# A change to a kernel

A Trainium2 kernel in Tile. Each change is traced through the code before it is run; then its result is given, and at the end why.

## The inputs

From the reference program:

~~~python
kernel_name = 'mk_gnn_resnorm_d1_gnn_r8_62d724'
~~~

The reference program's inputs, by name, type and shape:

~~~text
x: float32 [8192, 256]
src: int32 [131072]
dst: int32 [131072]
edge_attr_64: float32 [131072, 64]
L0_gnn_w_e: float32 [64, 256]
L0_gnn_b_e: float32 [256]
L0_gnn_w1: float32 [256, 256]
L0_gnn_b1: float32 [256]
L0_gnn_w2: float32 [256, 256]
L0_gnn_b2: float32 [256]
L0_gnn_bn1_g: float32 [256]
L0_gnn_bn1_b: float32 [256]
L0_gnn_in_w: float32 [768, 256]
L0_gnn_in_b: float32 [768]
L0_gnn_out_w: float32 [256, 256]
L0_gnn_out_b: float32 [256]
L0_gnn_bn2_g: float32 [256]
L0_gnn_bn2_b: float32 [256]
L0_gnn_m_w1: float32 [256, 512]
L0_gnn_m_b1: float32 [512]
L0_gnn_m_w2: float32 [512, 256]
L0_gnn_m_b2: float32 [256]
L0_gnn_bn3_g: float32 [256]
L0_gnn_bn3_b: float32 [256]
~~~

## The kernel

This version passes the check below.

~~~python
from contextlib import ExitStack
import concourse.bass as bass
import concourse.tile as tile
from concourse import mybir
from concourse.bass import ds
from concourse.masks import make_identity
from concourse._compat import with_exitstack
FP = mybir.dt.float32
I32 = mybir.dt.int32
AF = mybir.ActivationFunctionType
ALU = mybir.AluOpType
AX = mybir.AxisListType
PSUM = bass.MemoryType.PSUM
DRAM = bass.MemoryType.DRAM
PE = mybir.EngineType.PE
P = 128
N, C, E, ED, H, NPG = 8192, 256, 131072, 64, 4, 32
DH = C // H
KC = C // P
BE = 1024
NB = E // BE
NH = 4
WN = P // NH
TJ = BE // NH // P
TB = NH * TJ
QR = 32
EQ = P // QR
NPB = N // NB
WB = 160
WL = 48
CH = 512
NCH = N // CH
BPC = NB // NCH
TN = CH // P
GT = P // NPG
NX = 20
ND = 2
NV = 26
TAIL = 104
SPLIT = 122
AGG_ROWS = N + 2 * P
AHEAD = 10.0
LATE = 12.0
TAIL_LATE = 10.6
TE = 1
RS = 1.0 / (1.0 + 1e-5) ** 0.5
LN_EPS = 1e-5
REST = -1.0
PAUSE = -2.0
def slack(b):
    p = min(max(0.5, b / NB), (b + 1) / NB) if b < NB // 2 else max(min(0.5, (b + 1) / NB), b / NB)
    return min(WL, -8 * (-(2 + 2 * WL * (p * (1 - p)) ** 0.5) // 8))
SLACK = [int(slack(b)) for b in range(NB)]
def first_node(b):
    return b * NPB - SLACK[b]
def window(b):
    return NPB + 2 * SLACK[b]
VECS = ["b1", "b2", "bn1_g", "bn1_b", "in_b", "out_b", "bn2_g", "bn2_b", "m_b1", "m_b2", "bn3_g", "bn3_b"]
@with_exitstack
def gnn_kernel(ctx: ExitStack, tc: tile.TileContext, x, src, dst, edge_attr, w, out):
    nc = tc.nc
    const = ctx.enter_context(tc.tile_pool(name="const", bufs=1))
    dram = ctx.enter_context(tc.tile_pool(name="dram", bufs=1, space=DRAM))
    srcd = const.tile([P, ND * NH, TJ], I32, name="srcd")
    for b in range(ND):
        for m in range(EQ):
            (nc.sync, nc.scalar)[m % 2].dma_start(
                srcd[m * QR : (m + 1) * QR, b * NH : (b + 1) * NH, :],
                src[b * BE : (b + 1) * BE].rearrange("(g j r m) -> m r g j", j=TJ, r=QR, m=EQ)[m],
            )
    ident = const.tile([P, P], FP, name="ident")
    make_identity(nc, ident)
    iota_n = const.tile([P, WB], FP, name="iota_n")
    nc.gpsimd.iota(iota_n, pattern=[[1, WB]], base=0, channel_multiplier=0, allow_small_or_imprecise_dtypes=True)
    iota_p = const.tile([P, 1], FP, name="iota_p")
    nc.gpsimd.iota(iota_p, pattern=[[0, 1]], base=0, channel_multiplier=1, allow_small_or_imprecise_dtypes=True)
    eps_t = const.tile([P, 1], FP, name="eps_t")
    nc.vector.memset(eps_t, LN_EPS)
    sel = const.tile([P, P], FP, name="sel")
    nc.vector.memset(sel, 0.0)
    for h in range(2):
        nc.vector.memset(sel[h * ED : h * ED + 1, :], 1.0)
    xb = dram.tile([N, C], FP, name="xb")
    agg = dram.tile([AGG_ROWS, C], FP, name="agg")
    srci = const.tile([P, NB, TB], I32, name="srci")
    rel = const.tile([P, NB, TB], FP, name="rel")
    wrow = const.tile([P, NB], FP, name="wrow")
    width = const.tile([1, 1], I32, name="width")
    we = const.tile([P, C], FP, name="we")
    be = const.tile([P, C], FP, name="be")
    w1 = const.tile([P, KC, C], FP, name="w1")
    w2 = const.tile([P, KC, C], FP, name="w2")
    mw1 = const.tile([P, KC, 2 * C], FP, name="mw1")
    mw2 = const.tile([P, 2 * KC, C], FP, name="mw2")
    inT = const.tile([P, KC, 3 * C], FP, name="inT")
    outT = const.tile([P, KC, C], FP, name="outT")
    nrows = sum(w[v].shape[0] // P for v in VECS)
    vec = const.tile([P, nrows], FP, name="vec")
    col = {}
    r = 0
    for v in VECS:
        n = w[v].shape[0] // P
        col[v] = (r, n)
        r += n
    def v_(name, i=0, n=1):
        return vec[:, col[name][0] + i : col[name][0] + i + n]
    bd = const.tile([P, TN, H, GT, NPG], FP, name="bd")
    s1 = const.tile([P, KC], FP, name="s1")
    s2 = const.tile([P, KC], FP, name="s2")
    s3 = const.tile([P, KC], FP, name="s3")
    s12 = const.tile([P, KC], FP, name="s12")
    cA = const.tile([P, KC], FP, name="cA")
    c3 = const.tile([P, KC], FP, name="c3")
    diag = const.tile([P, KC, P], FP, name="diag")
    c3row = const.tile([P, C], FP, name="c3row")
    fast = ExitStack()
    epool = fast.enter_context(tc.tile_pool(name="edge", bufs=1))
    npool = fast.enter_context(tc.tile_pool(name="node", bufs=1))
    pps = fast.enter_context(tc.tile_pool(name="fast_ps", bufs=1, space=PSUM))
    def bank():
        return pps.tile([P, CH], FP, name="at", tag="at", bufs=3)
    def bank2():
        return pps.tile([P, 2, CH], FP, name="pe", tag="pe", bufs=2)
    xs_of, fetches, marks, mark_at = {}, [], [], [0.0, 0]
    def matmul(ps, *args, **kw):
        ins = nc.tensor.matmul(ps, *args, **kw).ins
        if marks and marks[-1][1] is ps.tensor:
            marks.pop()
        marks.append([mark_at[0], ps.tensor, ins])
    def begin(t, spread=0.0):
        new = marks[mark_at[1] :]
        for i, mark in enumerate(new):
            mark[0] += spread * (i + 1) / len(new)
        mark_at[:] = [t, len(marks)]
    def hold_fetches():
        i = 0
        for n, fetch in enumerate(fetches):
            if n:
                tc.add_manual_dep(
                    fetch, fetches[n - 1].name,
                    mybir.DependencyInfo(mybir.DependencyClass.NoSync, mybir.DependencyReason.DATA), reason="in order",
                )
            while i < len(marks) and marks[i][0] <= n * 1.254 - AHEAD:
                i += 1
            if i:
                tc.add_manual_dep(
                    fetch, marks[i - 1][2].name,
                    mybir.DependencyInfo(mybir.DependencyClass.Sync, mybir.DependencyReason.DATA), reason="hold",
                )
    def gather(b):
        xs = epool.tile([P, NH, TJ, C], FP, name="xs", tag="xs", bufs=4)
        for h in range(NH):
            for j in range(TJ):
                idx = srcd[:, b * NH + h, j : j + 1] if b < ND else srci[:, b, h * TJ + j : h * TJ + j + 1]
                fetches.append(
                    nc.gpsimd.indirect_dma_start(
                        out=xs[:, h, j, :],
                        out_offset=None,
                        in_=x if b < NX else xb[:, :],
                        in_offset=bass.IndirectOffsetOnAxis(ap=idx, axis=0),
                    ).ins
                )
        xs_of[b] = xs
    ea_of = {}
    def load_edges(b):
        ea = ea_of[b] = epool.tile([P, QR + NH * EQ * ED], FP, name="ea", tag="ea", bufs=2)
        for j in range(TJ):
            for i in range(ED // QR):
                p0, c0 = j * ED + i * QR, (1 - i) * QR
                nc.sync.dma_start(
                    ea[p0 : p0 + QR, c0 : c0 + NH * EQ * ED].rearrange("r (g d) -> r g d", g=NH),
                    edge_attr[b * BE : (b + 1) * BE, :].rearrange("(g j r m) d -> j r g (m d)", j=TJ, r=QR, m=EQ)[j],
                )
    gather(0)
    gather(1)
    eaT_of, spots = {}, []
    def between():
        for do in spots:
            do()
    def edge_transpose(b):
        ea = ea_of.pop(b)
        eaT = eaT_of[b] = epool.tile([P, NH * EQ, QR], FP, name="eaT", tag="eaT", bufs=2)
        nc.vector.transpose(eaT, ea[:, QR:].rearrange("p (g d) -> p g d", d=ED)[:, :, :QR])
    pe_of, msg_of, oh_of, pw_of, newest = {}, {}, {}, {}, {}
    def edge_products(b, pairs=range(0, NH, 2)):
        eaT = eaT_of[b].rearrange("p (h m) r -> p h (m r)", h=NH)
        for h in pairs:
            pe = bank2().rearrange("p i (u c) -> p i u c", u=2)
            half = [slice(i * ED, (i + 1) * ED) for i in range(2)]
            if b < NX:
                for i, rows in enumerate(half):
                    matmul(
                        pe[:, i], sel[rows, :], be[rows, None, :].to_broadcast([ED, 2, C]), start=True, stop=False, skip_group_check=True
                    )
            for u in range(2):
                for i, rows in enumerate(half):
                    matmul(
                        pe[:, i, u, :], eaT[rows, h + u], we[rows, :], start=(b >= NX), stop=True, skip_group_check=True
                    )
            pe_of[b, h] = pe
    def next_edges(b):
        if b < NB:
            edge_transpose(b)
        if b + 2 < NB:
            load_edges(b + 2)
    def edge_messages(b, pairs=range(0, NH, 2), of_pair=range(2)):
        xs = xs_of[b]
        if b not in msg_of:
            msg_of[b] = epool.tile([P, NH, TJ, C], FP, name="msg", tag="msg", bufs=3)
        msg = msg_of[b]
        n = 2 if b < NB - 1 else 1
        for h in pairs:
            pe = pe_of[b, h]
            for u in of_pair[::n]:
                hs = slice(h + u, h + u + n)
                for js in [slice(0, TJ)] if n == 2 or h + u < NH - 1 else [slice(j, j + 1) for j in range(TJ)]:
                    nc.vector.tensor_add(
                        msg[:, hs, js].rearrange("p u i c -> p i u c"), pe[:, js, u : u + n, :],
                        xs[:, hs, js].rearrange("p u i c -> p i u c"),
                    )
                    nc.scalar.activation(msg[:, hs, js], msg[:, hs, js], AF.Relu)
        between()
    def edge_hot(b):
        oh = oh_of[b] = epool.tile([P, TB, WN], FP, name="oh", tag="oh", bufs=2)
        for t0 in range(0, TB, TB // 2):
            ts = slice(t0, t0 + TB // 2)
            nc.vector.tensor_tensor(
                oh[:, ts],
                iota_n[:, None, :WN].to_broadcast([P, TB // 2, WN]),
                rel[:, b, ts, None].to_broadcast([P, TB // 2, WN]),
                ALU.is_equal,
            )
    def group_sums(pw, i, b, turns):
        for h, j in turns:
            matmul(
                pw[h * WN : (h + 1) * WN, i, :], oh_of[b][:, h * TJ + j, :], msg_of[b][:, h, j, :],
                start=(j == 0), stop=(j == TJ - 1), skip_group_check=True,
            )
    def some_sums(b, turns):
        if b not in pw_of:
            pw_of[b] = pps.tile([P, 2, C], FP, name="pw", tag="pw", bufs=1)
        group_sums(pw_of[b], 0, b, turns)
    def edge_sums(blocks):
        n = len(blocks)
        pw = pw_of.pop(blocks[0], None)
        if pw is None:
            pw = pps.tile([P, 2, C], FP, name="pw", tag="pw", bufs=1)
            for i, b in enumerate(blocks):
                group_sums(pw, i, b, [(h, j) for j in range(TJ) for h in range(NH)])
        ws = epool.tile([P, 2, C], FP, name="ws", tag="ws", bufs=2)
        newest["ws"] = nc.scalar.copy(ws[:, :n], pw[:, :n]).ins
        oh2 = epool.tile([P, 2, WB], FP, name="oh2", tag="oh2")
        for i, b in enumerate(blocks):
            wn = window(b)
            nc.vector.tensor_scalar(oh2[:, i, :wn], iota_n[:, :wn], wrow[:, b : b + 1], None, ALU.is_equal)
        return blocks, ws, oh2
    def edge_place(blocks, ws, oh2):
        l2 = pps.tile([P, KC, C], FP, name="l2", tag="pw", bufs=1)
        last = len(blocks) - 1
        n = first_node(blocks[0])
        for i, b in enumerate(blocks):
            at, wn = first_node(b) - n, window(b)
            for k in range(KC):
                matmul(
                    l2[:, k, at : at + wn], ws[:, i, k * P : (k + 1) * P], oh2[:, i, :wn],
                    start=(i == 0 and k == 0), stop=(i == last), skip_group_check=True,
                )
        end = max(first_node(b) + window(b) for b in blocks)
        for c in range(max(n, 0) // CH, (min(end, N) - 1) // CH + 1):
            assert chunk[c]["v"]
            a, z = max(n, c * CH), min(end, (c + 1) * CH)
            xT = chunk[c]["xT"][:, :, a - c * CH : z - c * CH]
            newest["xT"] = nc.vector.tensor_add(xT, l2[:, :, a - n : z - n], xT).ins
    chunk = [{} for _ in range(NCH)]
    stated = [True]
    def load_nodes(n0, st, pool):
        xn = st["xn"] = pool.tile([P, TN, C], FP, name="xn", tag="xn", bufs=4)
        nc.sync.dma_start(xn, x[ds(n0, CH), :].rearrange("(t p) c -> p t c", p=P))
    with tc.tile_pool(name="setup", bufs=1) as sp:
        srci_r = npool.tile([P, BE], I32, name="srci_r", tag="y")
        nc.sync.dma_start(srci_r, src.rearrange("(s e) -> s e", s=NB))
        load_edges(0)
        dsti_r = npool.tile([P, BE], I32, name="dsti_r", tag="h1")
        for h in range(2):
            nc.sync.dma_start(we[h * ED : (h + 1) * ED, :], w["w_e"])
        load_edges(1)
        nc.sync.dma_start(be, w["b_e"][None, :].to_broadcast([P, C]))
        nc.sync.dma_start(dsti_r, dst.rearrange("(s e) -> s e", s=NB))
        in_r = npool.tile([P, 3 * KC, C], FP, name="in_r", tag="m1")
        out_r = npool.tile([P, KC, C], FP, name="out_r", tag="vn")
        vec_r = npool.tile([nrows, P], FP, name="vec_r", tag="pr")
        for v in VECS:
            r, n = col[v]
            nc.sync.dma_start(vec_r[r : r + n, :], w[v].rearrange("(r p) -> r p", p=P))
        nc.sync.dma_start(in_r, w["in_w"].rearrange("(o p) c -> p o c", p=P))
        load_nodes(0, chunk[0], npool)
        nc.sync.dma_start(out_r, w["out_w"].rearrange("(o p) c -> p o c", p=P))
        load_nodes(CH, chunk[1], npool)
        srcf = npool.tile([P, NH * TJ, EQ, QR], FP, name="srcf", tag="zT")
        nc.vector.tensor_copy(srcf, srci_r.rearrange("s (t r m) -> s t m r", r=QR, m=EQ))
        for h in range(NH):
            ps = bank()[:, : TJ * NB].rearrange("p (j s) -> p j s", j=TJ)
            for j in range(TJ):
                nc.tensor.transpose(ps[:, j, :], srcf[:, h * TJ + j].rearrange("s m r -> s (m r)"), ident)
            nc.vector.tensor_copy(srci[:, :, h * TJ : (h + 1) * TJ].rearrange("p s j -> p j s"), ps)
        for b in range(2):
            edge_transpose(b)
            load_edges(b + 2)
        edge_products(0)
        next_edges(2)
        edge_messages(0)
        nc.vector.memset(bd, 0.0)
        def turned(rows, cols, no):
            for o in range(no):
                ps = bank()[:, : KC * P].rearrange("p (k n) -> p k n", k=KC)
                for k in range(KC):
                    nc.tensor.transpose(ps[:, k, :], rows[:, o, k * P : (k + 1) * P], ident)
                nc.scalar.copy(cols[:, :, o * P : (o + 1) * P], ps)
        turned(in_r, inT, 3 * KC)
        ps = bank()[:, :nrows]
        nc.tensor.transpose(ps, vec_r, ident[:nrows, :nrows])
        nc.vector.tensor_copy(vec, ps)
        for s, g in ((s1, "bn1_g"), (s2, "bn2_g"), (s3, "bn3_g")):
            nc.vector.tensor_scalar(s, v_(g, 0, KC), RS, None, ALU.mult)
        nc.vector.tensor_add(s12, s1, s2)
        t1 = sp.tile([P, KC], FP, name="t1")
        t2 = sp.tile([P, KC], FP, name="t2")
        nc.vector.tensor_mul(t1, s1, v_("b2", 0, KC))
        nc.vector.tensor_mul(t2, s2, v_("out_b", 0, KC))
        nc.vector.tensor_add(t1, t1, v_("bn1_b", 0, KC))
        nc.vector.tensor_add(t2, t2, v_("bn2_b", 0, KC))
        nc.vector.tensor_add(cA, t1, t2)
        t3 = sp.tile([P, KC], FP, name="t3")
        nc.vector.tensor_mul(t3, s3, v_("m_b2", 0, KC))
        nc.vector.tensor_add(c3, t3, v_("bn3_b", 0, KC))
        turned(out_r, outT, KC)
        dstf = npool.tile([P, NH * TJ, EQ, QR], FP, name="dstf", tag="oT")
        nc.vector.tensor_copy(dstf, dsti_r.rearrange("s (t r m) -> s t m r", r=QR, m=EQ))
        dst3 = dstf.rearrange("s (h j) m r -> s h (j m r)", j=TJ)
        lo = sp.tile([P, NH], FP, name="lo")
        hi = sp.tile([P, NH], FP, name="hi")
        nc.vector.tensor_reduce(lo, dst3, AX.X, ALU.min)
        nc.vector.tensor_reduce(hi, dst3, AX.X, ALU.max)
        for h in range(NH):
            nc.vector.tensor_scalar(dst3[:, h], dst3[:, h], lo[:, h : h + 1], None, ALU.subtract)
        for h in range(NH):
            ps = bank()[:, : TJ * NB].rearrange("p (j s) -> p j s", j=TJ)
            for j in range(TJ):
                nc.tensor.transpose(ps[:, j, :], dstf[:, h * TJ + j].rearrange("s m r -> s (m r)"), ident)
            nc.vector.tensor_copy(rel[:, :, h * TJ : (h + 1) * TJ].rearrange("p s j -> p j s"), ps)
        base = sp.tile([P, 1], FP, name="base")
        top = sp.tile([P, 1], FP, name="top")
        wide_by = sp.tile([P, 1], FP, name="wide_by")
        ups = [b for b in range(1, NB) if SLACK[b] != SLACK[b - 1]]
        assert all(abs(SLACK[b] - SLACK[b - 1]) == 8 for b in ups)
        fell = [b for b in ups if SLACK[b] < SLACK[b - 1]]
        nc.vector.tensor_scalar(wide_by, iota_p, float(ups[0]), None, ALU.is_ge)
        for b in ups[1:]:
            nc.vector.scalar_tensor_tensor(
                wide_by, iota_p, float(b), wide_by, op0=ALU.is_lt if b in fell else ALU.is_ge, op1=ALU.add
            )
        nc.vector.tensor_scalar(wide_by, wide_by, 8.0, float(SLACK[0] - 8 * len(fell)), ALU.mult, ALU.add)
        nc.vector.tensor_scalar(base, iota_p, float(NPB), wide_by, ALU.mult, ALU.subtract)
        nc.vector.tensor_scalar(top, iota_p, float(NPB), wide_by, ALU.mult, ALU.add)
        over = sp.tile([P, 3, NH], FP, name="over")
        nc.vector.tensor_sub(over[:, 0, :], hi, lo)
        nc.vector.tensor_scalar(over[:, 0, :], over[:, 0, :], float(WN - 1), None, ALU.subtract)
        nc.vector.tensor_scalar(lo, lo, base, None, ALU.subtract)
        nc.vector.tensor_scalar(over[:, 1, :], lo, -1.0, None, ALU.mult)
        nc.vector.tensor_scalar(over[:, 2, :], hi, top, float(NPB - 1), ALU.subtract, ALU.subtract)
        worst = sp.tile([P, 1], FP, name="worst")
        nc.vector.tensor_reduce(worst, over.rearrange("p a h -> p (a h)"), AX.X, ALU.max)
        lo2 = npool.tile([P, NH, WN], FP, name="lo2", tag="qk")
        nc.vector.tensor_copy(lo2, lo[:, :, None].to_broadcast([P, NH, WN]))
        iota_w = sp.tile([P, 1], FP, name="iota_w")
        nc.vector.tensor_copy(iota_w, iota_p)
        for h in range(1, NH):
            step = sp.tile([P, 1], FP, name="step", tag="step", bufs=2)
            nc.vector.tensor_scalar(step, iota_p, float(h * WN), float(-WN), ALU.is_ge, ALU.mult)
            nc.vector.tensor_add(iota_w, iota_w, step)
        ps = bank()[:, : 2 * NB].rearrange("p (i s) -> p i s", i=2)
        nc.tensor.transpose(ps[:, 0, :], lo2.rearrange("p h n -> p (h n)"), ident)
        nc.tensor.transpose(ps[:, 1, :], worst.to_broadcast([P, P]), ident)
        nc.vector.tensor_scalar(wrow, ps[:, 0, :], iota_w, None, ALU.add)
        widthf = sp.tile([1, 1], FP, name="widthf")
        nc.vector.tensor_reduce(widthf, ps[0:1, 1, :], AX.X, ALU.max)
        nc.vector.tensor_scalar(widthf, widthf, 0.0, None, ALU.max)
        nc.vector.tensor_copy(width, widthf)
    def attention_front(n0, st, pool, bank):
        if "xn" not in st:
            load_nodes(n0, st, pool)
            yield REST
        xn = st["xn"]
        xT = st["xT"] = pool.tile([P, KC, CH], FP, name="xT", tag="xT", bufs=4)
        hA = st["hA"] = pool.tile([P, KC, CH], FP, name="hA", tag="hA", bufs=4)
        for k in range(KC):
            ps = bank()
            for t in range(TN):
                nc.tensor.transpose(ps[:, t * P : (t + 1) * P], xn[:, t, k * P : (k + 1) * P], ident)
            nc.scalar.copy(xT[:, k, :], ps)
            nc.scalar.activation(
                hA[:, k, :], xT[:, k, :], AF.Identity, scale=s12[:, k : k + 1], bias=cA[:, k : k + 1]
            )
        yield 0.9
        qk = st["qk"] = pool.tile([P, 2 * KC, CH], FP, name="qk", tag="qk")
        for o in range(2 * KC):
            ps = bank()
            for k in range(KC):
                matmul(
                    ps, inT[:, k, o * P : (o + 1) * P], xT[:, k, :], start=(k == 0), stop=(k == KC - 1)
                )
            nc.scalar.activation(qk[:, o, :], ps, AF.Identity, bias=v_("in_b", o))
            st["front"] = o == 2 * KC - 1
            yield 1.7
    def attention_back(st, pool, bank, bank2):
        xT, hA, qk = st["xT"], st["hA"], st["qk"]
        vn = pool.tile([P, TN, C], FP, name="vn", tag="vn")
        for t0 in range(0, TN, 2):
            ps = bank()
            for t in range(t0, t0 + 2):
                for k in range(KC):
                    matmul(
                        ps[:, (t - t0) * C : (t - t0 + 1) * C],
                        xT[:, k, t * P : (t + 1) * P],
                        inT[:, k, 2 * C :],
                        start=(k == 0),
                        stop=(k == KC - 1),
                    )
            nc.vector.tensor_copy(vn[:, t0 : t0 + 2, :].rearrange("p t c -> p (t c)"), ps)
            st["v"] = t0 + 2 == TN
            yield 1.7
        pr = pool.tile([P, TN, H, NPG], FP, name="pr", tag="pr")
        for hh in range(H // 2):
            two = bank2()
            for t in range(TN):
                for s in range(2):
                    a = t * P
                    matmul(
                        two[:, s, a : a + P],
                        qk[s * DH : (s + 1) * DH, hh, a : a + P],
                        qk[s * DH : (s + 1) * DH, KC + hh, a : a + P],
                        start=True,
                        stop=True,
                    )
            two4 = two.rearrange("p s (t k) -> p s t k", t=TN)
            for g in range(GT):
                q = slice(g * NPG, (g + 1) * NPG)
                nc.scalar.copy(pr[q, :, 2 * hh : 2 * hh + 2, :].rearrange("p t s k -> p s t k"), two4[q, :, :, q])
        st["scores"] = True
        yield 1.8
        prf = pr.rearrange("p t h k -> p (t h k)")
        pr3 = pr.rearrange("p t h k -> p (t h) k")
        mx = pool.tile([P, TN * H], FP, name="mx", tag="mx")
        nc.vector.tensor_reduce(mx, pr3, AX.X, ALU.max)
        parts = [slice(a, a + H) for a in range(0, TN * H, H)]
        for q in parts:
            nc.vector.tensor_sub(pr3[:, q], pr3[:, q], mx[:, q, None].to_broadcast([P, H, NPG]))
        nc.scalar.activation(prf, prf, AF.Exp, scale=1.0 / DH**0.5)
        yield PAUSE if stated[0] else 0.0
        sm = pool.tile([P, TN * H], FP, name="sm", tag="sm")
        nc.vector.tensor_reduce(sm, pr3, AX.X, ALU.add)
        nc.vector.reciprocal(sm, sm)
        for q in parts:
            nc.vector.tensor_mul(pr3[:, q], pr3[:, q], sm[:, q, None].to_broadcast([P, H, NPG]))
        for g in range(GT):
            q = slice(g * NPG, (g + 1) * NPG)
            nc.vector.transpose(bd[q, :, :, g, :].rearrange("p t h q -> p (t h) q"), pr3[q])
        yield REST
        oT = pool.tile([P, KC, CH], FP, name="oT", tag="oT")
        for k in range(KC):
            ps = bank()
            for t in range(TN):
                for s in range(2):
                    h = 2 * k + s
                    matmul(
                        ps[s * DH : (s + 1) * DH, t * P : (t + 1) * P],
                        vn[:, t, h * DH : (h + 1) * DH],
                        bd[:, t, h].rearrange("p g q -> p (g q)"),
                        start=True,
                        stop=True,
                    )
            nc.scalar.activation(oT[:, k, :], ps, AF.Identity, bias=v_("in_b", 2 * KC + k))
        yield 1.8
        for o in range(KC):
            ps = bank()
            for k in range(KC):
                matmul(
                    ps, outT[:, k, o * P : (o + 1) * P], oT[:, k, :], start=(k == 0), stop=(k == KC - 1)
                )
            nc.vector.scalar_tensor_tensor(
                hA[:, o, :], ps, s2[:, o : o + 1], hA[:, o, :], op0=ALU.mult, op1=ALU.add
            )
            st["done"] = o == KC - 1
            yield 1.7
    def dense(n0, st, pool, bank, a=0, z=CH, own=("h1", "m1", "zT", "y", "")):
        assert st["done"]
        w, cs = z - a, slice(a, z)
        tiles = [(t // P, min(P, w - t)) for t in range(0, w, P)]
        whole, nt, part = w // P, len(tiles), w / CH
        groups = ([(P, slice(0, whole))] if whole else []) + ([(w % P, slice(whole, nt))] if w % P else [])
        xr = st["xn"][:, a // P : a // P + nt, :]
        tT, hA = st["xT"][:, :, cs], st["hA"][:, :, cs]
        def layer(wt, nk, o, act):
            ps = bank()[:, :w]
            for k in range(nk):
                matmul(
                    ps, wt[:, k, o * P : (o + 1) * P], act[:, k, :], start=(k == 0), stop=(k == nk - 1)
                )
            return ps
        h1 = pool.tile([P, KC, w], FP, name="h1", tag=own[0])
        for o in range(KC):
            newest["relu"] = nc.scalar.activation(h1[:, o, :], layer(w1, KC, o, tT), AF.Relu, bias=v_("b1", o)).ins
            yield 1.7 * part
        for o in range(KC):
            newest["dense"] = nc.vector.scalar_tensor_tensor(
                hA[:, o, :], layer(w2, KC, o, h1), s1[:, o : o + 1], hA[:, o, :], op0=ALU.mult, op1=ALU.add
            ).ins
            yield 1.7 * part
        m1 = pool.tile([P, 2 * KC, w], FP, name="m1", tag=own[1])
        for o in range(2 * KC):
            newest["relu"] = nc.scalar.activation(m1[:, o, :], layer(mw1, KC, o, hA), AF.Relu, bias=v_("m_b1", o)).ins
            yield 1.7 * part
        zT = pool.tile([P, KC, w], FP, name="zT", tag=own[2])
        for o in range(KC):
            nc.scalar.activation(
                zT[:, o, :], hA[:, o, :], AF.Identity, scale=s3[:, o : o + 1], bias=c3[:, o : o + 1]
            )
        y = pool.tile([P, nt, C], FP, name="y", tag=own[3])
        st6 = pool.tile([P, TN, 6], FP, name="st", tag="st" + own[4])
        mv = pool.tile([P, TN, 2], FP, name="mv", tag="mv" + own[4])
        for o in range(KC):
            newest["dense"] = nc.vector.tensor_add(zT[:, o, :], layer(mw2, 2 * KC, o, m1), zT[:, o, :]).ins
            yield 3.4 * part
        for t2 in range(0, nt, 2):
            n2 = min(2, nt - t2)
            ps = bank()[:, : n2 * C].rearrange("p (t c) -> p t c", t=n2)
            for t, wt in tiles[t2 : t2 + n2]:
                for k in range(KC):
                    nc.tensor.transpose(
                        ps[:wt, t - t2, k * P : (k + 1) * P], zT[:, k, t * P : t * P + wt], ident
                    )
            for wt, ts in groups:
                lo, hi = max(ts.start, t2), min(ts.stop, t2 + n2)
                if lo < hi:
                    nc.vector.tensor_add(y[:wt, lo:hi, :], ps[:wt, lo - t2 : hi - t2, :], xr[:wt, lo:hi, :])
        for t, wt in tiles:
            nc.vector.bn_stats(st6[:wt, t, :], y[:wt, t, :])
            nc.vector.bn_aggr(mv[:wt, t, :], st6[:wt, t, :])
        rstd = pool.tile([P, TN], FP, name="rstd", tag="rstd" + own[4])
        for wt, ts in groups:
            nc.scalar.activation(rstd[:wt, ts], mv[:wt, ts, 1], AF.Sqrt, bias=eps_t[:wt])
        st["dense"] = z == CH
        yield 0.9 * part
        for wt, ts in groups:
            nc.vector.reciprocal(rstd[:wt, ts], rstd[:wt, ts])
        for t, wt in tiles:
            nc.vector.tensor_scalar(
                y[:wt, t, :], y[:wt, t, :], mv[:wt, t, 0:1], rstd[:wt, t : t + 1], ALU.subtract, ALU.mult
            )
        for wt, ts in groups:
            n = wt * (ts.stop - ts.start)
            nc.sync.dma_start(
                out[ds(n0 + a + ts.start * P, n), :].rearrange("(t p) c -> p t c", p=wt), y[:wt, ts, :]
            )
        yield 0.0
    def dense_rows(n0, st, pool, bank, a, own=("h1", "m1", "zT", "y", ""), ahead=False):
        assert st["done"]
        cs = slice(a, a + P)
        xT, hA = st["xT"][:, :, cs], st["hA"][:, :, cs]
        y = pool.tile([P, C], FP, name="y", tag=own[3])
        st6 = pool.tile([P, 6], FP, name="st", tag="st" + own[4])
        mv = pool.tile([P, 2], FP, name="mv", tag="mv" + own[4])
        rstd = pool.tile([P, 1], FP, name="rstd", tag="rstd" + own[4])
        xc = pool.tile([P, C], FP, name="xc", tag=own[2])
        nc.vector.tensor_add(xc, st["xn"][:, a // P, :], c3row)
        def sum_of_x():
            ps = bank()[:, :C]
            nc.tensor.matmul(ps, ident, xc, start=True, stop=False, skip_group_check=True)
            return ps
        def layer(wt, nk, outs, act):
            ps = [bank()[:, :P] for _ in outs]
            for k in range(nk):
                for i, o in enumerate(outs):
                    nc.tensor.matmul(
                        ps[i], wt[:, k, o * P : (o + 1) * P], act[:, k, :], start=(k == 0), stop=(k == nk - 1)
                    )
            return zip(outs, ps)
        if ahead:
            out_ps = sum_of_x()
            yield 0.45
        h1 = pool.tile([P, KC, P], FP, name="h1", tag=own[0])
        for o in range(KC):
            for _, ps in layer(w1, KC, [o], xT):
                newest["relu"] = nc.scalar.activation(h1[:, o, :], ps, AF.Relu, bias=v_("b1", o)).ins
            yield 0.45
        for o, ps in layer(w2, KC, range(KC), h1):
            newest["dense"] = nc.vector.scalar_tensor_tensor(
                hA[:, o, :], ps, s1[:, o : o + 1], hA[:, o, :], op0=ALU.mult, op1=ALU.add
            ).ins
        yield 0.9
        m1 = pool.tile([P, 2 * KC, P], FP, name="m1", tag=own[1])
        for o0 in range(0, 2 * KC, 2):
            for o, ps in layer(mw1, KC, range(o0, o0 + 2), hA):
                newest["relu"] = nc.scalar.activation(m1[:, o, :], ps, AF.Relu, bias=v_("m_b1", o)).ins
            yield 0.9
        if not ahead:
            out_ps = sum_of_x()
            yield 0.45
        for k in range(KC):
            nc.tensor.matmul(
                out_ps[:, k * P : (k + 1) * P], hA[:, k, :], diag[:, k, :], start=False, stop=False,
                skip_group_check=True,
            )
        yield 0.45
        for k in range(2 * KC):
            nc.tensor.matmul(
                out_ps, m1[:, k, :], mw2[:, k, :], start=False, stop=(k == 2 * KC - 1), skip_group_check=True
            )
            if k == KC - 1:
                yield 0.9
        nc.vector.bn_stats(st6, out_ps)
        nc.vector.bn_aggr(mv, st6)
        nc.scalar.activation(rstd, mv[:, 1:2], AF.Sqrt, bias=eps_t)
        yield 0.9
        nc.vector.reciprocal(rstd, rstd)
        nc.vector.tensor_scalar(y, out_ps, mv[:, 0:1], rstd, ALU.subtract, ALU.mult)
        nc.sync.dma_start(out[ds(n0 + a, P), :], y)
        yield 0.0
    xp_of = {}
    steps = [[("m1", 0, 2), ("y", 2, 1)], [("h1", 3, 1), ("zT", 4, 1)], [("m1", 5, 2), ("y", 7, 1)],
             [("h1", 8, 1), ("zT", 9, 1)], [("m1", 10, 2), ("y", 12, 1)], [("h1", 13, 1), ("zT", 14, 1)],
             [("y", 15, 1)]]
    def rows(ap, c, n):
        return ap[c * CH : (c + n) * CH, :].rearrange("(p t) c -> p t c", p=P)
    def copy_load(i):
        for tag, c, n in steps[i] if i < len(steps) else []:
            xp = xp_of[c] = npool.tile([P, n * TN, C], FP, name="xp", tag=tag)
            nc.sync.dma_start(xp, rows(x, c, n))
    def copy_stream(i):
        for _, c, n in steps[i] if 0 <= i < len(steps) else []:
            xp = xp_of[c]
            for r in range(n * TN):
                nc.vector.tensor_add(xp[:, r, :], xp[:, r, :], be)
                if r == n * TN - 1:
                    nc.sync.dma_start(rows(xb, c, n), xp)
                    xp_of.pop(c)
                yield
    copying = [iter(())]
    def copy_some(n=1):
        for _ in range(n):
            next(copying[0], None)
    class Work:
        def __init__(self, n):
            self.streams = [[] for _ in range(n)]
            self.rest, self.turn, self.owed = [0] * n, 0, 0.0
            self.at, self.placed_at = [0.0] * n, 0.0
        def add(self, stream, ready, gen):
            self.streams[stream].append((ready, gen))
        def may(self, i):
            s = self.streams[i]
            return s and not self.rest[i] and s[0][0]()
        def run(self, us):
            self.owed += us
            n = len(self.streams)
            self.rest = [max(r - 1, 0) for r in self.rest]
            while self.owed > 0:
                turns = [i % n for i in range(self.turn, self.turn + n)]
                i = next((i for i in turns if self.may(i)), None)
                if i is None:
                    break
                t = next(self.streams[i][0][1], None)
                if t is None:
                    self.streams[i].pop(0)
                elif t in (REST, PAUSE):
                    self.rest[i] = 2 if t == REST else 1
                else:
                    self.owed -= t
                    self.turn = (i + 1) % n
                    if t > 0:
                        between()
            self.owed = min(self.owed, 2.0)
        def step(self, t, until):
            n = len(self.streams)
            for i in [k % n for k in range(self.turn, self.turn + n)]:
                while self.streams[i] and self.streams[i][0][0]() and t >= self.at[i]:
                    d = next(self.streams[i][0][1], None)
                    if d is None:
                        self.streams[i].pop(0)
                        self.at[i] = max(self.at[i], self.placed_at)
                    elif d == REST:
                        self.at[i] = t + 6.0
                    elif d > 0:
                        t += d
                        self.at[i], self.turn = t + 0.5, (i + 1) % n
                        return t
            later = [a for a, q in zip(self.at, self.streams) if q and q[0][0]() and a > t]
            return min([until, *later])
        def finish(self):
            while any(self.streams):
                self.run(1e9)
    BACK, FRONT, DENSE, DENSE2 = range(4)
    work = Work(4)
    PER = 5.1
    PER_X = 4.2
    OTHER = ("vn", "qk", "oT", "pr", "o")
    placed = -1
    with tc.manual_schedule(engines={PE}):
        def last_of(c, z=CH):
            return max(b for b in range(NB) if first_node(b) < c * CH + z)
        def summed(c, z=CH):
            last = last_of(c, z)
            return lambda: placed >= last and chunk[c].get("done") and not xp_of and b > 2
        for c in range(NCH):
            st, before, same = chunk[c], chunk[c - 1], chunk[c - 4]
            front = attention_front(c * CH, st, npool, bank)
            if c < 2:
                next(front)
            work.add(
                FRONT,
                lambda c=c, b=before, s=same: (c < 1 or b.get("scores"))
                and (c < 4 or s.get("dense")),
                front,
            )
            work.add(BACK, lambda s=st: s.get("front"), attention_back(st, npool, bank, bank2))
            if c < NCH - 2:
                work.add(DENSE, summed(c), dense(c * CH, st, npool, bank))
        def banks_of_last():
            one = bank2()
            yield one[:, 0]
            yield bank()
            yield bank()
            two = bank2()
            yield bank()
            yield two[:, 0]
            yield two[:, 1]
            yield one[:, 1]
            yield bank()
            yield bank()
        last_banks = banks_of_last()
        for i, c, a, z in (
            (DENSE2, NCH - 2, 0, CH // 2), (DENSE, NCH - 2, CH // 2, CH), (DENSE2, NCH - 1, 0, P),
            (DENSE, NCH - 1, P, 2 * P), (DENSE2, NCH - 1, 2 * P, 3 * P), (DENSE, NCH - 1, 3 * P, CH),
        ):
            own = [OTHER] if i == DENSE2 else []
            if c < NCH - 1:
                d = dense(c * CH, chunk[c], npool, bank, a, z, *own)
            elif z < CH:
                d = dense_rows(c * CH, chunk[c], npool, bank, a, *own)
            else:
                d = last_part = dense_rows(c * CH, chunk[c], npool, lambda: next(last_banks), a, ahead=True)
            ready = summed(c, z)
            if i == DENSE2:
                ready = lambda r=ready: r() and chunk[NCH - 1].get("done")
            work.add(i, ready, d)
        spots.append(copy_some)
        early = ExitStack()
        early.enter_context(tc.manual_schedule(engines={mybir.EngineType.DVE, mybir.EngineType.Activation}))
        sums, waiting = None, []
        b = 0
        while b < TAIL:
            if b == NV:
                early.close()
                stated[0] = False
            blocks, per = range(b, b + 2), 2 * (PER_X if b < NX else PER)
            begin(10.035 * b + max(LATE, min(22.0 + (b > 8) * 4, 46.0 - b)), 20.07)
            copying[0] = copy_stream(b // 2 - 1)
            for i in blocks:
                if i + 2 < NB:
                    gather(i + 2)
                if 4 <= i < 8:
                    wt, name = ((w1, "w1"), (w2, "w2"), (mw1, "m_w1"), (mw2, "m_w2"))[i - 4]
                    nc.sync.dma_start(wt, w[name].rearrange("(k p) m -> p k m", p=P))
            if b == 12:
                ps = bank()[:, : 2 * C].rearrange("p (i c) -> p i c", i=2)
                for i, cols in enumerate((s3, c3)):
                    for k in range(KC):
                        nc.tensor.transpose(
                            ps[:, i, k * P : (k + 1) * P], cols[:, k : k + 1].to_broadcast([P, P]), ident
                        )
                nc.vector.tensor_mul(mw2, mw2, ps[:, 0, None, :].to_broadcast([P, 2 * KC, C]))
                nc.vector.tensor_copy(c3row, ps[:, 1, :])
                for k in range(KC):
                    nc.vector.tensor_scalar(diag[:, k], ident, s3[:, k : k + 1], None, ALU.mult)
            if b:
                edge_products(b)
                edge_messages(b)
                next_edges(b + 2)
            if waiting:
                sums = edge_sums(waiting)
            waiting = list(blocks)
            if not stated[0]:
                work.run(0.35 * per)
            edge_products(b + 1)
            edge_messages(b + 1)
            next_edges(b + 3)
            if stated[0]:
                for i in blocks:
                    edge_hot(i)
                    copy_some(2)
            work.run((0.3 if stated[0] else 0.1) * per)
            copy_load(b // 2)
            if sums:
                edge_place(*sums)
                placed, sums = sums[0][-1], None
            work.run(0.2 * per)
            if not stated[0]:
                for i in blocks:
                    edge_hot(i)
            work.run((0.5 if stated[0] else 0.35) * per)
            copy_some(4 * TN)
            b += 2
        came = [7.9 + 10.035 * (i + 1) for i in range(NB)]
        t, l, s = came[b - 2] + 20, b - 2, b - 2
        p, m = [b, 0], [b, 0]
        added = dict((i, came[i] + 2.0) for i in range(b))
        half, summed_at, bank_free = {}, {}, t
        last_sums = [(h, j) for h in range(NH) for j in range(TJ)]
        work.at = [t] * len(work.streams)
        begin(0.0, 20.07)
        def onward(at):
            last = 0 if at[0] < SPLIT else NH - 1 if at is m and at[0] == NB - 1 else 1
            at[:] = [at[0] + 1, 0] if at[1] == last else [at[0], at[1] + 1]
        while l < NB:
            begin(t - TAIL_LATE)
            times = [1e9] * 4
            if l < s:
                times[0] = summed_at[l] + (1.5 if l < SPLIT else 0.7)
            elif s < m[0]:
                times[1] = max(added[s] + 1.2, bank_free)
                if s == NB - 1:
                    times[1] = max(came[s] + (0.9 if s in pw_of else -0.6), bank_free)
            if p[0] < min(SPLIT, NB):
                if m[0] == p[0]:
                    times[2] = added[p[0] - 1]
            elif p[0] < NB and (p[0] - 1, p[1]) < tuple(m):
                times[2] = half.get((p[0] - 1, p[1]), added[p[0] - 1])
            if (m[0], m[1] // 2 if m[0] == NB - 1 else m[1]) < tuple(p):
                times[3] = came[m[0]]
                if m[0] == NB - 1:
                    times[3] -= 2.5 * (NH - 1 - m[1]) + 0.7
                elif m[0] >= SPLIT and not m[1]:
                    times[3] -= 2.5
            if t >= times[0]:
                edge_place(*sums)
                placed = l
                t += 0.75 if l < SPLIT else 0.6
                bank_free = work.placed_at = t + 0.7
                l += 1
            elif t >= times[1]:
                if s < NB - 1:
                    sums = edge_sums([s])
                    summed_at[s] = t = t + 1.2
                    s += 1
                elif s not in pw_of:
                    some_sums(s, last_sums[:-1])
                    t += 0.8
                    next(last_part)
                    t += 0.45
                else:
                    some_sums(s, last_sums[-1:])
                    sums = edge_sums([s])
                    summed_at[s] = t = t + 0.5
                    s += 1
            elif t >= times[3]:
                with ExitStack() as behind:
                    for i, ins in newest.items():
                        if i in ("ws", "xT") or SPLIT <= m[0] and (m[0] < NB - 1 or (i == "dense") == (m[1] == NH - 1)):
                            behind.enter_context(tc.issue_after(ins))
                    if m[0] == NB - 1:
                        edge_messages(m[0], (m[1] // 2 * 2,), [m[1] % 2])
                    else:
                        edge_messages(m[0], (2 * m[1],) if m[0] >= SPLIT else range(0, NH, 2))
                if m[0] < SPLIT:
                    added[m[0]] = max(t, came[m[0]], added[m[0] - 1] + 0.5) + 2.0
                else:
                    half[tuple(m)] = added[m[0]] = max(t, times[3]) + 1.3
                onward(m)
            elif t >= times[2]:
                i, k = p
                if not k and i + 2 < NB:
                    gather(i + 2)
                edge_products(i, (2 * k,) if i >= SPLIT else range(0, NH, 2))
                if k or i < SPLIT:
                    next_edges(i + 2)
                if not k:
                    edge_hot(i)
                t += 1.0 if i >= SPLIT else 2.1
                onward(p)
            else:
                t = work.step(t, min(times))
        work.finish()
    hold_fetches()
    fast.close()
    wide = nc.values_load(width[0:1, 0:1])
    with tc.If(wide > 0):
        with tc.tile_pool(name="gen", bufs=1) as pool, tc.tile_pool(name="gen_ps", bufs=1, space=PSUM) as ps_pool:
            iota_g = pool.tile([P, P], FP, name="iota_g")
            nc.vector.tensor_copy(iota_g, iota_n[:, :P])
            before = pool.tile([P, P], FP, name="before")
            nc.vector.tensor_scalar(before, iota_g, iota_p, None, ALU.is_lt)
            spare = pool.tile([P, 1], FP, name="spare")
            nc.vector.tensor_scalar(spare, iota_p, float(AGG_ROWS - P), None, ALU.add)
            zeros = pool.tile([P, C], FP, name="zeros")
            nc.vector.memset(zeros, 0.0)
            nc.sync.dma_start(
                agg.rearrange("(p r) c -> p r c", p=P), zeros[:, None, :].to_broadcast([P, AGG_ROWS // P, C])
            )
            with tc.For_i(0, E, P * TE) as e0:
                ea = pool.tile([P, TE, ED], FP, name="gea")
                nc.sync.dma_start(ea, edge_attr[ds(e0, P * TE), :].rearrange("(p j) d -> p j d", j=TE))
                si = pool.tile([P, TE], I32, name="gsi")
                nc.sync.dma_start(si, src[ds(e0, P * TE)].rearrange("(p j) -> p j", j=TE))
                di = pool.tile([P, TE], I32, name="gdi")
                nc.sync.dma_start(di, dst[ds(e0, P * TE)].rearrange("(p j) -> p j", j=TE))
                df = pool.tile([P, TE], FP, name="gdf")
                nc.vector.tensor_copy(df, di)
                xs = pool.tile([P, TE, C], FP, name="gxs")
                for j in range(TE):
                    nc.gpsimd.indirect_dma_start(
                        out=xs[:, j, :],
                        out_offset=None,
                        in_=xb[:, :],
                        in_offset=bass.IndirectOffsetOnAxis(ap=si[:, j : j + 1], axis=0),
                    )
                for j in range(TE):
                    tp = ps_pool.tile([ED, P], FP, name="gtp", bufs=1)
                    nc.tensor.transpose(tp, ea[:, j, :], ident)
                    et = pool.tile([ED, P], FP, name="get", bufs=2)
                    nc.scalar.copy(et, tp)
                    pe = ps_pool.tile([P, C], FP, name="gpe", bufs=2)
                    nc.tensor.matmul(pe, et, we[:ED, :], start=True, stop=True)
                    msg = pool.tile([P, C], FP, name="gmsg", bufs=2)
                    nc.vector.tensor_add(msg, pe, xs[:, j, :])
                    nc.scalar.activation(msg, msg, AF.Relu)
                    d = df[:, j : j + 1]
                    pt = ps_pool.tile([P, P], FP, name="gpt", bufs=1)
                    nc.tensor.transpose(pt, d.to_broadcast([P, P]), ident)
                    same = pool.tile([P, P], FP, name="gsame", bufs=2)
                    nc.vector.tensor_scalar(same, pt, d, None, ALU.is_equal)
                    pw = ps_pool.tile([P, C], FP, name="gpw", bufs=2)
                    nc.tensor.matmul(pw, same, msg, start=True, stop=True)
                    ws = pool.tile([P, C], FP, name="gws", bufs=2)
                    nc.vector.tensor_copy(ws, pw)
                    dup = pool.tile([P, 4], FP, name="gdup", bufs=2)
                    scr = pool.tile([P, P], FP, name="gscr", bufs=2)
                    nc.vector.scalar_tensor_tensor(
                        scr, same, 1.0, before, op0=ALU.mult, op1=ALU.mult, accum_out=dup[:, 0:1]
                    )
                    nc.vector.tensor_scalar(dup[:, 1:2], dup[:, 0:1], 0.0, None, ALU.is_gt)
                    nc.vector.tensor_sub(dup[:, 2:3], spare, d)
                    nc.vector.tensor_mul(dup[:, 3:4], dup[:, 1:2], dup[:, 2:3])
                    wi = pool.tile([P, 1], I32, name="gwi", bufs=2)
                    nc.vector.tensor_add(wi, dup[:, 3:4], d)
                    nc.gpsimd.indirect_dma_start(
                        out=agg[:, :],
                        out_offset=bass.IndirectOffsetOnAxis(ap=wi[:, :1], axis=0),
                        in_=ws,
                        in_offset=None,
                        compute_op=ALU.add,
                    )
        with tc.tile_pool(name="gfin", bufs=1) as pool, tc.tile_pool(name="gfin_ps", bufs=1, space=PSUM) as ps_pool:
            def gbank():
                return ps_pool.tile([P, CH], FP, name="gat", tag="gat", bufs=4)
            def gbank2():
                return ps_pool.tile([P, 2, CH], FP, name="gat2", tag="gat2", bufs=2)
            with tc.For_i(0, N, CH) as n0:
                st = {}
                for _ in attention_front(n0, st, pool, gbank):
                    pass
                for _ in attention_back(st, pool, gbank, gbank2):
                    pass
                tn = pool.tile([P, TN, C], FP, name="tn")
                nc.sync.dma_start(tn, agg[ds(n0, CH), :].rearrange("(t p) c -> p t c", p=P))
                for k in range(KC):
                    ps = gbank()
                    for t in range(TN):
                        nc.tensor.transpose(ps[:, t * P : (t + 1) * P], tn[:, t, k * P : (k + 1) * P], ident)
                    nc.vector.tensor_add(st["xT"][:, k, :], ps, st["xT"][:, k, :])
                for _ in dense(n0, st, pool, gbank):
                    pass
_WEIGHTS = ["w_e", "b_e", "w1", "b1", "w2", "b2", "bn1_g", "bn1_b", "in_w", "in_b", "out_w", "out_b",
            "bn2_g", "bn2_b", "m_w1", "m_b1", "m_w2", "m_b2", "bn3_g", "bn3_b"]
_INS = ["x", "src", "dst", "edge_attr_64"] + [f"L0_gnn_{n}" for n in _WEIGHTS]
def kernel(**inputs):
    import numpy as _np
    import concourse.bacc as _bacc
    from concourse.bass_utils import run_bass_kernel_spmd as _run
    nc = _bacc.Bacc("TRN2", target_bir_lowering=False, num_devices=1)
    arrays, args = {}, {}
    for name in _INS:
        a = _np.ascontiguousarray(inputs[name])
        arrays[f"in_{name}_dram"] = a
        args[name] = nc.dram_tensor(
            f"in_{name}_dram", a.shape, mybir.dt.from_np(a.dtype), kind="ExternalInput"
        ).ap()
    out = nc.dram_tensor("out_0_dram", (N, C), FP, kind="ExternalOutput").ap()
    with tile.TileContext(nc) as tc:
        gnn_kernel(
            tc, args["x"], args["src"], args["dst"], args["edge_attr_64"],
            {n: args[f"L0_gnn_{n}"] for n in _WEIGHTS}, out,
        )
    r = _run(nc, [arrays], core_ids=[0])
    return r.results[0]["out_0_dram"]
~~~

## The check

Each version is built for the chip and then run in the instruction-level simulator with its race detector on. The run must end, and the outputs must be finite and agree with the reference within bounds. A version can fail by a data race, a semaphore race, a deadlock, NaN or inf, wrong values, a read of memory that it has not written, or a refusal by the build. The simulator fills memory that was never written with NaN and refuses most reads of bytes that still belong to an earlier tile. Tile gives a tile its slot at its first write; tiles of one tag take their slots in the order in which the code first writes them, while other ready work may be reordered; a deadlock over slots is found when the kernel is built.

## Change 1, to the kernel above

~~~diff
--- before.py
+++ after.py
@@ -430,31 +430,29 @@
             st["v"] = t0 + 2 == TN
             yield 1.7
         pr = pool.tile([P, TN, H, NPG], FP, name="pr", tag="pr")
-        for hh in range(H // 2):
-            two = bank2()
-            for t in range(TN):
-                for s in range(2):
-                    a = t * P
-                    matmul(
-                        two[:, s, a : a + P],
-                        qk[s * DH : (s + 1) * DH, hh, a : a + P],
-                        qk[s * DH : (s + 1) * DH, KC + hh, a : a + P],
-                        start=True,
-                        stop=True,
-                    )
-            two4 = two.rearrange("p s (t k) -> p s t k", t=TN)
-            for g in range(GT):
-                q = slice(g * NPG, (g + 1) * NPG)
-                nc.scalar.copy(pr[q, :, 2 * hh : 2 * hh + 2, :].rearrange("p t s k -> p s t k"), two4[q, :, :, q])
+        HH = H // 2
+        scs = [bank()[:, : TN * HH * NPG].rearrange("p (t h k) -> p t h k", t=TN, h=HH) for _ in range(2)]
+        for t in range(TN):
+            for hh in range(HH):
+                for g in range(GT):
+                    q, n = slice(g * NPG, (g + 1) * NPG), slice(t * P + g * NPG, t * P + (g + 1) * NPG)
+                    for s in range(2):
+                        rows = slice(s * DH, (s + 1) * DH)
+                        matmul(
+                            scs[s][q, t, hh, :], qk[rows, hh, n], qk[rows, KC + hh, n],
+                            start=True, stop=True, skip_group_check=True,
+                        )
         st["scores"] = True
         yield 1.8
         prf = pr.rearrange("p t h k -> p (t h k)")
         pr3 = pr.rearrange("p t h k -> p (t h) k")
-        mx = pool.tile([P, TN * H], FP, name="mx", tag="mx")
-        nc.vector.tensor_reduce(mx, pr3, AX.X, ALU.max)
+        mx = pool.tile([P, 2, TN, HH], FP, name="mx", tag="mx")
+        prs = pr.rearrange("p t (h s) k -> p s t h k", s=2)
+        for s in range(2):
+            nc.vector.tensor_reduce(mx[:, s].rearrange("p t h -> p (t h)"), scs[s].rearrange("p t h k -> p (t h) k"), AX.X, ALU.max)
+        for s in range(2):
+            nc.vector.tensor_sub(prs[:, s], scs[s], mx[:, s, :, :, None].to_broadcast([P, TN, HH, NPG]))
         parts = [slice(a, a + H) for a in range(0, TN * H, H)]
-        for q in parts:
-            nc.vector.tensor_sub(pr3[:, q], pr3[:, q], mx[:, q, None].to_broadcast([P, H, NPG]))
         nc.scalar.activation(prf, prf, AF.Exp, scale=1.0 / DH**0.5)
         yield PAUSE if stated[0] else 0.0
         sm = pool.tile([P, TN * H], FP, name="sm", tag="sm")
~~~

### Trace

1. The diff has two parts, both in `attention_back`.
- Scores: the `bank2()` tiles `two` (tag "pe"), their 16 full 128×128 matmuls and 8 `nc.scalar.copy` calls into `pr` go. Two `bank()` tiles `scs[0]`, `scs[1]` (tag "at", bufs=3) come, viewed [128, 4, 2, 32], written by 64 matmuls of 64×32×32.
- Softmax front: `mx` becomes [128, 2, 4, 2]. The max and the subtraction read `scs[s]` in PSUM after `yield 1.8`. The subtraction is now the first write of `pr`, through `prs`.

2. Shapes and head mapping. `TN * HH * NPG` = 4·2·32 = 256 fp32 columns, inside the 512 of one bank. Trip t=0, hh=0, g=0, s=0: `scs[0][0:32, 0, 0, :]`, columns 0..31, lhsT `qk[0:64, 0, 0:32]`, rhs `qk[0:64, 2, 0:32]`. Trip t=2, hh=1, g=1, s=1: partitions 32..63, columns 160..191, `qk[64:128, 1, 288:320]` against `qk[64:128, 3, 288:320]`. Last trip t=3, hh=1, g=3, s=1: partitions 96..127, columns 224..255, nodes 480..511. Each is the diagonal block the old copy took from `two4[q, :, :, q]`. `prs` splits the head index as 2·hh + s, matching the old `pr[q, :, 2*hh : 2*hh+2, :]`. All 128 × 256 values of each bank are written once.

3. Is the tile position legal? Rows start at 0 or 64, and both operands start on the same partition. Outputs start at 0, 32, 64, 96 with M=32. The Trainium skill, "TensorE: Matmul & The Clock Gate", allows tile positions at 0/32/64/96 taken from the operands' start partitions and measures 4×4 packing. `group_sums` also writes `pw[96:128]` with M=32 in this kernel. The pair K=64, M=32 is a 2×4 grid of tiles made from those 32-strips.

4. Do two row tiles collide in one bank? The Trainium skill, "PSUM — Partial Sum Buffer", says different row tiles may not use one bank at once, while column tiles may. Rows 0..63 always write `scs[0]` and rows 64..127 always write `scs[1]`; the index `s` in `scs[s][q, t, hh, :]` keeps them in separate tiles, hence separate banks.

5. Written bits. Every matmul has `start=True, stop=True`. The start clears bits of the bank in its quadrant, not data, and no later matmul accumulates onto these columns, so earlier blocks keep their values.

6. Vector operands. `tensor_reduce` reads PSUM [128, 8, 32] and writes `mx[:, s]` as [128, 8]; (t h) merges with stride 32 in PSUM and stride 1 in `mx`. `tensor_sub` has one PSUM input, one SBUF broadcast input and output `prs[:, s]` with free steps 128, 64, 1: three free dims. `pr` is fully written by s=0,1 before the Exp reads `prf`. The removed copies carried the PE→ACT and ACT→DVE waits; Tile derives PE→DVE from the tiles instead. `qk` is still last read by matmuls traced before `st["scores"] = True`.

7. The new lifetime: two of three "at" slots are held across `yield 1.8`. Before the change no "at" tile in this generator crossed a yield. What is traced in the gap? In `Work.run` the turn passes to FRONT, then DENSE, DENSE2, then BACK. `st["scores"]` enables the next front, whose first step takes two banks (k=0,1), or only loads and yields REST when c ≥ 2. A `dense` step takes one bank, the last compute step two. One slot is free, and such tiles can pass through it one after another if each is released without BACK's readers.

8. Does engine order block that? PE is in stated order throughout; DVE and ACT are also in stated order while b < NV = 26. Front: bank A takes the free slot, ACT copies it out, bank B reuses it. Its readers are on ACT, and nothing on ACT ahead of them needs BACK's max, since the Exp is traced later. Dense steps whose reader is on DVE come before BACK's `tensor_reduce` in DVE order and depend only on earlier-traced work. The b == 12 bank is read at once on DVE as well. Whether Tile hands a new tile any free slot or rotates strictly is not in the printed lines. The pool is described as allocation from a free pool. Under strict rotation, the second tile in the gap would need `scs[0]`'s slot.

9. Follow that worse case. Gap tile B waits for the release of `scs[0]`, that is for `tensor_reduce` and `tensor_sub` on DVE. For b ≥ 26 DVE may reorder, and those two depend on the score matmuls, already earlier on PE, and on the slots of `mx` and `pr`, whose earlier tiles were read in the previous chunk. For b < 26, a DVE instruction traced in the gap that depends on PE work behind B would close a cycle: `run` can end in the gap, and `edge_place` or `edge_messages` follow. That cycle exists only with rotation; with a free pool B takes A's slot and PE moves on.

10. Can `scs` itself lack slots? It needs two of three. Other long holders: `out_ps` in `dense_rows`, and its `layer` with two banks at once. DENSE2 entries need `chunk[NCH-1].get("done")`. The DENSE `dense_rows` entries need `summed`, which holds `chunk[c].get("done")` for c = 15. `last_part` is advanced at s = 127, long after that. By then every `attention_back` has been traced, so none overlaps `scs`.

11. Tags "pr" and "qk" are shared. `vec_r` (tag "pr") is consumed in setup. `pr`'s first write moves later, past the yield; DENSE2's `y` on "pr" starts only after chunk 15 is done. The copy stream uses "m1", "y", "h1", "zT", untouched here. The next front's `qk` write waits only for the 64 matmuls, earlier on PE.

12. Marks. `matmul` merges consecutive marks on one tensor; `scs` alternate, so 64 marks appear where there were 2. `begin` spreads times by index, still ascending, so the marks chosen by `hold_fetches` shift. Could a fetch n, of block n/8, be held on a matmul that needs it? At b=50 the mark time starts at 501.75 + 12 = 513.75; fetch 400 holds on times ≤ 501.6 − 10 = 491.6, inside iteration 46 (473.6 to 493.7). Every mark of an iteration is at least its start time, and sums of block 50 are traced at iteration 52. The spread stays within the same 20.07 window whatever the count, so held marks remain earlier iterations.

13. Fallback branch: `gbank` has bufs=4 and the generators run straight through, so `scs` is read at once. PSUM stays 4 + 4 banks there and 3 + 4 + 1 in the fast path.

14. Weighing: values, coverage and bank separation hold on every schedule. The riskiest new access is the DVE read of `scs` after `yield 1.8`, with two of three "at" slots held; it is closed by gap tiles each having their reader traced before the next `bank()`, and by the `done` condition in `summed`. A slot deadlock at build is possible under strict rotation, and a refusal of the 64×32 tile less so. The forecast is a pass.

Verdict before the run: it passes the check (chance of passing: 70 in 100).

### Result

The version passed the check.

## Why change 1 passed

A near version failed with a data race:

~~~text
PsumBankConflict: PSUM bank conflict (core 0): PE WRITE(at_676) and the earlier PE WRITE(at_676) both use PSUM bank 0, partitions 0-31, and nothing orders them: the earlier instruction is PE instruction #132 and engine PE is only synchronized with PE instructions through #99. PSUM collision: two Tensor Engine matmuls from different row tiles (stationary operands at SBUF partitions 0 and 64, tiling mode 64x32) write the same PSUM bank quadrant (partitions 0-31 and 0-31) without ordering. The PE array runs different row tiles of one tiling mode concurrently; on trn2 this is NRT error 1004 (PSUM_COLLISION) at 4 or more fp32 columns per matmul and silently wrong sums at 1-2 columns.
[cut]
~~~

From that version to this one:

~~~diff
--- before.py
+++ after.py
@@ -431,7 +431,8 @@
             yield 1.7
         pr = pool.tile([P, TN, H, NPG], FP, name="pr", tag="pr")
-        sc = bank().rearrange("p (t h k) -> p t h k", t=TN, h=H)
+        HH = H // 2
+        scs = [bank()[:, : TN * HH * NPG].rearrange("p (t h k) -> p t h k", t=TN, h=HH) for _ in range(2)]
         for t in range(TN):
-            for hh in range(H // 2):
+            for hh in range(HH):
                 for g in range(GT):
                     q, n = slice(g * NPG, (g + 1) * NPG), slice(t * P + g * NPG, t * P + (g + 1) * NPG)
@@ -439,5 +440,5 @@
                         rows = slice(s * DH, (s + 1) * DH)
                         matmul(
-                            sc[q, t, 2 * hh + s, :], qk[rows, hh, n], qk[rows, KC + hh, n],
+                            scs[s][q, t, hh, :], qk[rows, hh, n], qk[rows, KC + hh, n],
                             start=True, stop=True, skip_group_check=True,
                         )
@@ -446,10 +447,11 @@
         prf = pr.rearrange("p t h k -> p (t h k)")
         pr3 = pr.rearrange("p t h k -> p (t h) k")
-        sc3 = sc.rearrange("p t h k -> p (t h) k")
-        mx = pool.tile([P, TN * H], FP, name="mx", tag="mx")
-        nc.vector.tensor_reduce(mx, sc3, AX.X, ALU.max)
+        mx = pool.tile([P, 2, TN, HH], FP, name="mx", tag="mx")
+        prs = pr.rearrange("p t (h s) k -> p s t h k", s=2)
+        for s in range(2):
+            nc.vector.tensor_reduce(mx[:, s].rearrange("p t h -> p (t h)"), scs[s].rearrange("p t h k -> p (t h) k"), AX.X, ALU.max)
+        for s in range(2):
+            nc.vector.tensor_sub(prs[:, s], scs[s], mx[:, s, :, :, None].to_broadcast([P, TN, HH, NPG]))
         parts = [slice(a, a + H) for a in range(0, TN * H, H)]
-        for q in parts:
-            nc.vector.tensor_sub(pr3[:, q], sc3[:, q], mx[:, q, None].to_broadcast([P, H, NPG]))
         nc.scalar.activation(prf, prf, AF.Exp, scale=1.0 / DH**0.5)
         yield PAUSE if stated[0] else 0.0
~~~

The weakest place is the innermost loop `for s in range(2)`. It issues two matmuls back to back whose operands `qk[rows, hh, n]` start at SBUF partition 0 and 64, which are two row tiles. Both write the same partitions `q`.

The deciding rule is in the Trainium skill, "PSUM — Partial Sum Buffer": column tiles may share a bank, but different row tiles may not write one bank at once unless software orders them. The message states the same rule and the same error 1004.

The near version wrote `sc[q, t, 2 * hh + s, :]`, all 512 columns in one `bank()` tile. Its message names two PE writes to `at_676`, partitions 0-31, with stationary operands at partitions 0 and 64. That is g=0 with s=0 and s=1, likely the first pair, columns 0..31 and 32..63. Disjoint columns and queue order did not separate them.

This version takes two `bank()` tiles and writes `scs[s][q, t, hh, :]`, 256 columns each. Rows 0..63 reach only `scs[0]`, rows 64..127 only `scs[1]`. The kernel before the change was protected the same way by `two[:, s, a : a + P]`, one bank per `s`. The chip itself: not run.

The trace in hindsight. Step 4 decided it. Step 14 named the `scs` read after the yield as riskiest; the near version failed on bank separation instead.

Step 7 is false in "whose first step takes two banks (k=0,1)". For c < 2, `next(front)` traces that step before the block loop, so chunk 0's scores enable a `qk` step of chunk 1 with one bank. For c ≥ 2 the first step only loads. Step 13 is false in "PSUM stays 4 + 4 banks there": `two = bank2()` was the only use of `bank2` in `attention_back`, so after the change nothing calls `gbank2` and the fallback branch's pool `gfin_ps` takes only the 4 banks of `gbank`.

Steps 8 and 9 rested on slot allocation that is not printed. The pass settles that this schedule builds without a slot deadlock, so that feared second fault is absent. It also settles step 3's doubt: the build accepts the 64×32 tile. How slots rotate stays open.

To carry over. When matmuls with K below 128 are repacked into shared PSUM tiles, list each one's operand start partition and output bank, and check that unordered matmuls from different row tiles of one tiling mode never write the same bank and quadrant, even at disjoint columns.
